# A change to a kernel

A Trainium2 kernel in raw Bass. Each change is traced through the code before it is run; then its result is given, and at the end why.

## The inputs

From the reference program:

~~~python
kernel_name = 'mk_adaln_ffn_d1_seqx_r8_3cc887'
~~~

The reference program's inputs, by name, type and shape:

~~~text
x: float32 [4, 256, 128]
cond_64: float32 [4, 64]
mask_BxS_bf1: bool [4, 256]
L0_cond_g_norm: float32 [128]
L0_cond_Wq: float32 [128, 1024]
L0_cond_Wkv: float32 [128, 128]
L0_cond_q_scale: float32 [64]
L0_cond_k_scale: float32 [64]
L0_cond_null_attn_bias: float32 [16]
L0_cond_w0: float32 [1, 128]
L0_cond_b0: float32 [128]
L0_cond_g0: float32 [128]
L0_cond_w1: float32 [128, 128]
L0_cond_b1: float32 [128]
L0_cond_g1: float32 [128]
L0_cond_w2: float32 [128, 16]
L0_cond_b2: float32 [16]
L0_cond_Wout: float32 [1024, 128]
L0_cond_g_out: float32 [128]
L0_ffn_n1_w: float32 [128]
L0_ffn_n2_w: float32 [128]
L0_ffn_wq: float32 [128, 128]
L0_ffn_wk: float32 [128, 128]
L0_ffn_wv: float32 [128, 128]
L0_ffn_wo: float32 [128, 128]
L0_ffn_qn_w: float32 [8]
L0_ffn_kn_w: float32 [8]
L0_ffn_gate_w: float32 [4, 128]
L0_ffn_e0_up: float32 [256, 128]
L0_ffn_e0_down: float32 [128, 256]
L0_ffn_e1_w1: float32 [256, 128]
L0_ffn_e1_w2: float32 [256, 128]
L0_ffn_e1_down: float32 [128, 256]
L0_ffn_e2_l1: float32 [256, 128]
L0_ffn_e2_l2: float32 [256, 256]
L0_ffn_e2_l3: float32 [256, 256]
L0_ffn_e2_l4: float32 [128, 256]
L0_ffn_e3_down: float32 [128, 128]
L0_ffn_e3_up: float32 [256, 128]
L0_ffn_e3_out: float32 [128, 256]
~~~

## The kernel

This version passes the check below. Parts that the changes do not touch are left out, as marked.

~~~python
from contextlib import ExitStack
import concourse.bass as bass
from concourse import mybir
F32 = mybir.dt.float32
BF16 = mybir.dt.bfloat16
U8 = mybir.dt.uint8
ALU = mybir.AluOpType
ACT = mybir.ActivationFunctionType
AX = mybir.AxisListType
P = 128
B, S, D = 4, 256, 128
T = S // P
H, DH = 16, 64
M = H // 2
HD = D // H
HID = 256
E = 4
SLOT = (0, 1, 0, 0, 1, 0)
PART_STEPS = 8
GATE_STEPS = 21
PROJECTED_AT = (0, 0, 3072, 1024)
OFF = 32
DN = D - OFF
KEYS = S + 1
GT = 3 * P
TW = GT + S
XS = 3 * P
EPS = 1.1920929e-07
FAR = 1e30
ROOM = 60.0
C_GN, C_N1, C_N2, C_QS, C_KS, C_NULL = range(6)
C_ALL = C_NULL + 1
R_GO, R_W0, R_B0, R_G0, R_B1, R_G1 = (D * i for i in range(6))
R_QS, R_KS = (6 * D + DH * i for i in range(2))
R_QN, R_KN = 6 * D + 2 * DH, 6 * D + 2 * DH + HD
R_ALL = R_KN + HD
A_KV, A_W1, A_W2 = 0, P, 2 * P
A_Q = A_W2 + H
A_O = A_Q + H * DH
A_ALL = A_O + M * D
W_QKV = 0
W_O = W_QKV + 3 * D
W_G = W_O + DN
# ... lines 44 to 51 left out
W_DN = W_U3 + HID
W_ALL = W_DN + E * 2 * DN
def adaln_ffn(nc, x_d, cols_d, rows_d, small_d, mask_d, wa_d, wb_d, out_d):
    with ExitStack() as ctx:
        def sb(name, shape, dt=F32):
            return ctx.enter_context(nc.sbuf_tensor(name, shape, dt))
        def ps(name, shape):
            return ctx.enter_context(nc.psum_tensor(name, shape, F32))
        def sem(name):
            return ctx.enter_context(nc.semaphore(name))
        table_d = nc.dram_tensor("bias_table", (H, TW), F32, kind="Internal").ap()
        zinv_d = nc.dram_tensor("softmax_inverse_sums", (B, P, S), F32, kind="Internal").ap()
# ... lines 64 to 69 left out
        wa = sb("wa", [P, A_ALL])
        wb = sb("wb", [P, W_ALL])
        ident = sb("ident", [P, P])
        sum_rows = sb("sum_rows", [P, 4, 32])
# ... lines 74 to 166 left out
        xfT = keys_space[:, 0:B * S].rearrange("p (b i) -> p b i", b=B)
        h0 = o_raw[:, 0:2, :]
        h1 = o_raw[:, 2:4, :]
        h2a = o_raw[:, 4:6, :]
        h2b = o_raw[:, 6:8, :]
        h2c = on[:, 0:2, :]
        h3a = on[:, 2, :]
        h3b = on[:, 3:5, :]
        th1 = on[:, 5:7, :]
        si1 = spread[:, 0:2, :]
        banks = ps("banks", [P, 4096])
        sc = banks[:, 0:2048]
        oa = banks[:, 2048:3072]
        tm = banks[:, 3072:4096]
        turned_bf = banks[:].bitcast(BF16)[:, 2048:4096]
        zb = tm[:, 0:512]
        mb = tm[:, 512:1024]
        hb2 = mb[:, 0:S]
        yo2 = zb[:, S:S + T * DN]
        names = """ld_x ld_cols ld_rows ld_small ld_mask ld_wa ld_wb
            consts zeroed cleared sums_cleared mask_ready shifts pos_ready
# ... lines 188 to 191 left out
            qk_chunk qk_x exp_done px_exp px_ready mult_done pv_done z_done o_evac
            zmax_done zinv_ready zinv_stored zinv_spread on_ready y_done y_parts y_stat y_var y_rstd y_norm x2_done
            r_stat r_var r_rstd h2_ready h2_turned hT2_ready qkv_done raw_ready sq2_ready s64_ready l64_ready r64_ready qkn_ready
            v2_done sq_x_ready p3_dve
            v2f_ready part_done parts_ready parts_turned operands2_ready qk2_chunk exp2_done pv2_done o2_evac o2_turned ao_ready ao_turned
            aoT_ready wo_done x3_done p4_dve
            f_stat f_var f_rstd f_ready f_turned xfT_ready gate_done lg_ready gate_w xs_ready gates
            gate_exp res_part u_done u_act silu_a h1_ready down_done stored""".split()
        s = {n: sem(n) for n in names}
        block = ctx.enter_context(nc.Block())
        def spread_from(dram, b, g, e):
            src = dram[b]
            return bass.AP(tensor=src.tensor, offset=src.offset + (2 * g + e) * S, ap=[[0, DH], [32 * S, 4], [1, S]])
        def tiles(a, b):
            return a[:, bass.ds(T * b, T)]
        def quarter(a, h):
            return a[:, 4 * h:4 * (h + 1)]
        def home(a, i):
            return a[:, T * (i % 2):T * (i % 2 + 1)]
        def slot(t):
            return banks[:, 1024 * (t % 3):1024 * (t % 3 + 1)]
        def halves(a, n):
            return a.rearrange("p (a c) -> p a c", a=n)
        @block.sync
        def _(sp):
            sp.dma_start(x[:], x_d.rearrange("(n p) d -> p n d", p=P)).then_inc(s["ld_x"], 16)
            sp.dma_start(rows[:], bass.AP(tensor=rows_d.tensor, offset=0, ap=[[0, P], [1, R_ALL]])).then_inc(s["ld_rows"], 16)
            sp.dma_start(cols[:], cols_d).then_inc(s["ld_cols"], 16)
            sp.dma_start(small[:], small_d).then_inc(s["ld_small"], 16)
            sp.dma_start(wa[:], wa_d).then_inc(s["ld_wa"], 16)
            sp.dma_start(mask_u8[:], mask_d).then_inc(s["ld_mask"], 16)
            sp.dma_start(wb[:], wb_d).then_inc(s["ld_wb"], 16)
            sp.wait_ge(s["table_ready"], 1)
            sp.dma_start(table_d, table[:]).then_inc(s["table_stored"], 16)
            sp.wait_ge(s["table_stored"], 16)
            for g in range(2):
                for e in range(2):
                    src = bass.AP(tensor=table_d.tensor, offset=(8 * g + e) * TW + 1, ap=[[1, P], [2 * TW, 4], [1, S]])
                    sp.dma_start(eb0[:, e, 4 * g:4 * g + 4], src).then_inc(s[f"windows_loaded_{g}"], 16)
            for e in range(2):
                for k in range(2):
                    src = bass.AP(tensor=table_d.tensor, offset=e * TW + P - 1, ap=[[2 * TW, 1], [2 * TW, M], [1, 1]])
                    sp.dma_start(ebx[k:k + 1, e, :, k:k + 1], src, allow_slow_non_contiguous=True).then_inc(s["bias_loaded"], 16)
# ... lines 235 to 248 left out
            with sp.Fori(0, B) as b:
                sp.wait_ge(s["res_part"], T * E * (b + 1))
                sp.dma_start(out_d.rearrange("(b n p) d -> p b n d", p=P, n=T)[:, b], tiles(x, b)).then_inc(s["stored"], 16)
            sp.wait_ge(s["stored"], 16 * B)
# ... lines 253 to 255 left out
            def step(ins):
                n[0] += 1
                ins.then_inc(s["zeroed"], 1)
                pool.wait_ge(s["zeroed"], n[0])
# ... lines 260 to 275 left out
            def rstd(var, eps, ve_, out, ready, done, count, base):
                pool.wait_ge(ready, base + 1)
                pool.tensor_tensor(ve_, var, eps[:, 0:var.shape[1]], ALU.add).then_inc(count, 1)
                pool.wait_ge(count, base + 1)
                pool.tensor_tensor(out, ve_, minus_half[:, 0:var.shape[1]], ALU.pow).then_inc(done, 1)
            def inverse_roots(ss, out, ready, i, done):
                pool.wait_ge(s[ready], i + 1)
                pool.tensor_tensor(out, ss, minus_half[:, 0:ss.shape[1]], ALU.pow).then_inc(s[done], 1)
            def query_roots(t):
                inverse_roots(qss[:, t], qin[:, t], "qss_ready", t, "qinv_ready")
            def later_windows(g):
                pool.wait_ge(s[f"windows_loaded_{g}"], 32)
                pool.tensor_copy(eb1[:, :, 4 * g:4 * g + 4], eb0[:, :, 4 * g:4 * g + 4, 0:P]).then_inc(s["windows_copied"], 1)
# ... lines 289 to 303 left out
            def last_normalised():
                b = B - 1
                pool.wait_ge(s["zinv_spread"], 64 * B)
                pool.wait_ge(s["o_evac"], 2 * B)
                pool.tensor_tensor(ob[b % 2][:], ob[b % 2][:], spread[:], ALU.mult).then_inc(s["on_ready"], 1)
            def rstd_of_y(b):
                rstd(mv[:, :, 1], ln_eps, ve[:], rs[:], s["y_stat"], s["y_rstd"], s["y_var"], b)
# ... lines 311 to 314 left out
            def group_rstd(i):
                rstd(sum_sq[:, 0:T], rms_eps, ve_rms[:, 0:T], rs_rms[:, 0:T], s["r_stat"], s["r_rstd"], s["r_var"], i)
            def values2_in_place(b):
                pool.wait_ge(s["v2_done"], b + 1)
                if b:
                    pool.wait_ge(s["pv2_done"], 2 * b)
                pool.tensor_copy(v2f[:, :, :, 0:HD], v2[:, b]).then_inc(s["v2f_ready"], 1)
# ... lines 322 to 339 left out
        def _(act):
            nc_ = nc.scalar
            def bias_tanh(layer):
                act.wait_ge(s["bias_tanh_in"], layer + 1)
                nc_.activation(ht, hb, ACT.Tanh, scale=0.5).then_inc(s["bias_tanh"], 1)
            def bias_table():
                act.wait_ge(s["bias_top"], 1)
                nc_.activation(table[:, P - 1:P - 1 + S], mb[0:H, S:2 * S], ACT.Exp, bias=top[:, 3:4])
                nc_.activation(null_row, zeros[0:H, :], ACT.Exp, bias=top[:, 0:1]).then_inc(s["table_ready"], 1)
            def keys_values_raw(b):
                act.wait_ge(s["kv_proj"], b + 1)
                nc_.copy(kvs[:, b, 0:P - 1], zb[:, 0:P - 1])
                nc_.copy(kvs[:, b, P:KEYS], zb[:, P:KEYS]).then_inc(s["kv_raw"], 1)
            def keys_values_tokens(b):
                act.wait_ge(s["kv_turned"], b + 1)
                nc_.copy(kvt[:, b].rearrange("p t c -> p (t c)"), zb[:, 0:XS]).then_inc(s["kvt_ready"], 1)
            def key_norms():
                act.wait_ge(s["kvt_ready"], B)
                nc_.activation(ksq, kvt[:].rearrange("p b t c -> p (b t) c")[:, :, 0:DH], ACT.Square).then_inc(s["ksq_ready"], 1)
            def key_roots():
                nc_.preload_act_table(ACT.Sqrt)
                act.wait_ge(s["kss_ready"], 1)
                nc_.activation(ksr[:], kss[:], ACT.Sqrt).then_inc(s["ksr_ready"], 1)
            def keys_out(b):
                act.wait_ge(s["k_turned"], b + 1)
                at = 512 * (b % 2)
                nc_.activation(kT[:, b], oa[:, at:at + 2 * P], ACT.Copy, scale=qk_scale[:, 0:1])
                for e in range(2):
                    r = slice(DH * e, DH * (e + 1))
                    last = nc_.activation(kx[r, b, e], oa[r, at + 2 * P:at + 2 * P + 2], ACT.Copy, scale=qk_scale[r, 0:1])
                last.then_inc(s["kt_ready"], 1)
            def query_squares(t):
                act.wait_ge(s["q_proj"], t + 1)
                if t > 1:
                    act.wait_ge(s["qss_raw"], t - 1)
                nc_.activation(qsq[t % 2], slot(t).rearrange("p (h d) -> p h d", h=H), ACT.Square).then_inc(s["qsq_ready"], 1)
            def queries_out(t):
                act.wait_ge(s["q_turned"], t + 1)
                b, i = divmod(t, T)
                nc_.copy(qt[:, b, :, P * i:P * (i + 1)], halves(tm, M)).then_inc(s["qt_ready"], 1)
            act.wait_ge(s["cleared"], 1)
# ... lines 381 to 416 left out
            def group_read(i):
                at = PROJECTED_AT[i]
                act.wait_ge(s["qkv_done"], i + 1)
                group = halves(banks[:, at:at + 512 * T], T)
                if i > 1:
                    act.wait_ge(s["qkn_ready"], i - 1)
                nc_.copy(home(qk_raw, i), group[:, :, 0:2 * D]).then_inc(s["raw_ready"], 1)
            def group_values(i):
                at = PROJECTED_AT[i]
                act.wait_ge(s["qkv_done"], i + 1)
                group = halves(banks[:, at:at + 512 * T], T)
                nc_.copy(v2[:, i].rearrange("p t h d -> p t (h d)"), group[:, :, 2 * D:3 * D]).then_inc(s["v2_done"], 1)
            def group_squares(i):
                act.wait_ge(s["raw_ready"], i + 1)
                if i:
                    act.wait_ge(s["s64_ready"], i)
                nc_.activation(sq2, home(qk_raw, i), ACT.Square).then_inc(s["sq2_ready"], 1)
            def group_roots(i):
                act.wait_ge(s["s64_ready"], i + 1)
                nc_.activation(home(l64, i), home(v64, i), ACT.Ln).then_inc(s["l64_ready"], 1)
                act.wait_ge(s["l64_ready"], i + 1)
                nc_.activation(home(r64, i), home(l64, i), ACT.Exp, scale=-0.5).then_inc(s["r64_ready"], 1)
            def weights(b, c):
                act.wait_ge(s["qk_chunk"], 6 * b + c + 1)
                if b:
                    act.wait_ge(s["z_done"], 2 * b - 1 + c // 3)
                k = c % 3 // 2
                nc_.activation(pb[c], sc[:, 1024 * (c % 2):1024 * (c % 2 + 1)], ACT.Exp,
                               bias=key_shift[:, b, k:k + 1]).then_inc(s["exp_done"], 1)
            def extra_weights(b):
                act.wait_ge(s["qk_x"], b + 1)
                if b:
                    act.wait_ge(s["z_done"], 2 * b)
                nc_.activation(px[0:2], mb[0:2, 0:32].rearrange("p (e m q) -> p e m q", e=2, m=M), ACT.Exp,
                               bias=key_shift[0:2, b, 2:3]).then_inc(s["px_exp"], 1)
            def evacuate(b, g):
                act.wait_ge(s["pv_done"], 2 * b + g + 1)
                if b > 1:
                    act.wait_ge(s["y_done"], b - 1)
                nc_.copy(ob[b % 2][:, 4 * g:4 * g + 4], halves(oa, 4)).then_inc(s["o_evac"], 1)
            weights(0, 0)
            weights(0, 1)
# ... lines 459 to 475 left out
            def chunk2(b, c):
                nc_.activation(pb[c], sc[:, 1024 * SLOT[c]:1024 * (SLOT[c] + 1)], ACT.Exp, bias=shift2[:, 3:4]).then_inc(s["exp2_done"], 1)
            def evacuate2(b, g):
                nc_.copy(o2s[:, g], oa[:, 512 * g:512 * (g + 1)]).then_inc(s["o2_evac"], 1)
            def turned(b):
                act.wait_ge(s["ao_turned"], b + 1)
                nc_.copy(aoT[:], tm[:, 0:S]).then_inc(s["aoT_ready"], 1)
# ... lines 483 to 550 left out
            act.wait_ge(s["qk2_chunk"], 23)
            chunk2(3, 4)
            act.wait_ge(s["qk2_chunk"], 24)
            chunk2(3, 5)
            def gate_exponential(h):
                act.wait_ge(s["gates"], GATE_STEPS * h + 7)
                nc_.activation(quarter(ga[2], h), quarter(lg, h), ACT.Exp).then_inc(s["gate_exp"], 1)
            act.wait_ge(s["pv2_done"], 7)
            act.wait_ge(s["o2_turned"], 3)
            evacuate2(3, 1)
            turned(2)
            act.wait_ge(s["pv2_done"], 8)
            evacuate2(3, 0)
            gate_exponential(0)
            def unit(b, n, out, func=ACT.Gelu, scale=1.0, width=512):
                act.wait_ge(s["u_done"], 8 * b + n + 1)
                src = sc[:, 512 * (n % 4):512 * (n % 4) + width]
                nc_.activation(out, src if width < 512 else halves(src, 2), func, scale=scale).then_inc(s["u_act"], 1)
            def first_units(b):
                unit(b, 0, h2a)
                unit(b, 1, h3a, width=S)
                act.wait_ge(s["down_done"], 2 * b)
                unit(b, 2, h0)
                unit(b, 3, h2b)
            def tanh_unit(b):
                unit(b, 4, th1, ACT.Tanh, 0.5)
            def last_units(b):
                unit(b, 6, h3b)
                unit(b, 7, h2c)
            nc_.preload_act_table(ACT.Gelu)
            first_units(0)
            tanh_unit(0)
            turned(B - 1)
            last_units(0)
            first_units(1)
            tanh_unit(1)
            last_units(1)
            nc_.preload_act_table(ACT.Exp)
            gate_exponential(1)
            nc_.preload_act_table(ACT.Gelu)
            with act.Fori(2, B) as b:
                first_units(b)
                tanh_unit(b)
                last_units(b)
        @block.vector
        def _(dve):
            v = nc.vector
            n = [0]
            def step(ins):
                n[0] += 1
                ins.then_inc(s["bias_dve"], 1)
                dve.wait_ge(s["bias_dve"], n[0])
            def row(r, width=D):
                return rows[:, r:r + width]
            def bias_stats():
                for t in range(T):
                    last = v.bn_stats(bst[:, t], hb[:, t])
                step(last)
                for t in range(T):
                    last = v.bn_aggr(bmv[:, t], bst[:, t])
                last.then_inc(s["bias_var"], 1)
            def bias_norm(layer, gain):
                dve.wait_ge(s["bias_rstd"], layer + 1)
                for t in range(T):
                    last = v.tensor_scalar(hb[:, t], hb[:, t], bmv[:, t, 0:1], brs[:, t:t + 1], ALU.subtract, ALU.mult)
                step(last)
                v.tensor_tensor(hb, hb, row(gain)[:, None, :].to_broadcast([P, T, D]), ALU.mult).then_inc(s["bias_tanh_in"], 1)
            def bias_silu(layer):
                dve.wait_ge(s["bias_tanh"], layer + 1)
                v.scalar_tensor_tensor(hb, ht, 1.0, hb, ALU.add, ALU.mult).then_inc(s["bias_turn_in"], 1)
            def bias_transposed(layer):
                dve.wait_ge(s["bias_turned"], layer + 1)
                v.tensor_scalar(hT[:], mb[:, 0:S], 0.5, None, ALU.mult).then_inc(s["bias_hT"], 1)
            def transposed(h):
                dve.wait_ge(s["xt_done"], h + 1)
                gain = cols[:, C_GN:C_GN + 1]
                src = halves(sc[:, 512 * h:512 * (h + 1)], T)
                dst = xk[:, T * h:T * (h + 1)]
                v.tensor_scalar(dst[:, :, 0:P - 1], src[:, :, P - 2::-1], gain, None, ALU.mult)
                v.tensor_scalar(dst[:, :, P:S], src[:, :, S - 2:P - 2:-1], gain, None, ALU.mult)
                v.tensor_scalar(dst[:, :, S:KEYS], src[:, :, S - 1:S], gain, None, ALU.mult)
                v.tensor_scalar(xb[:, T * h:T * (h + 1)], src, gain, None, ALU.mult).then_inc(s["xb_ready"], 1)
            def key_sums():
                dve.wait_ge(s["ksq_ready"], 1)
                part = kss[:].rearrange("p b t -> p (b t)")
                v.tensor_reduce(part[:, :, None], ksq, AX.X, ALU.add).then_inc(s["kss_raw"], 1)
                dve.wait_ge(s["kss_raw"], 1)
                v.tensor_scalar(part, part, 1e-24, None, ALU.max).then_inc(s["kss_ready"], 1)
            def keys_scaled():
                dve.wait_ge(s["ksr_ready"], 1)
                v.reciprocal(kin[:], ksr[:]).then_inc(s["kinv_ready"], 1)
                dve.wait_ge(s["kinv_ready"], 1)
                n = 3 * B
                v.tensor_tensor(kn, kvt[:].rearrange("p b t c -> p (b t) c")[:, :, None, 0:DH].to_broadcast([P, n, 2, DH]),
                                kin[:].rearrange("p b t -> p (b t)")[:, :, None, None].to_broadcast([P, n, 2, DH]), ALU.mult).then_inc(s["kn_ready"], 1)
            def query_sums(t):
                dve.wait_ge(s["qsq_ready"], t + 1)
                v.tensor_reduce(qss[:, t, :, None], qsq[t % 2], AX.X, ALU.add).then_inc(s["qss_raw"], 1)
                dve.wait_ge(s["qss_raw"], t + 1)
                v.tensor_scalar(qss[:, t], qss[:, t], 1e-24, None, ALU.max).then_inc(s["qss_ready"], 1)
            def queries_scaled(t):
                dve.wait_ge(s["qinv_ready"], t + 1)
                if t > 1:
                    dve.wait_ge(s["q_turned"], t - 1)
                v.tensor_tensor(qn[t % 2].rearrange("p (h d) -> p h d", h=H), slot(t).rearrange("p (h d) -> p h d", h=H),
                                qin[:, t, :, None].to_broadcast([P, H, DH]), ALU.mult).then_inc(s["qn_ready"], 1)
            def x_stats(h):
                for t in range(4 * h, 4 * (h + 1)):
                    last = v.bn_stats(st_x[:, t], x[:, t])
                last.then_inc(s["x_parts"], 1)
                dve.wait_ge(s["x_parts"], h + 1)
                for t in range(4 * h, 4 * (h + 1)):
                    last = v.bn_aggr(mv_x[:, t], st_x[:, t])
                last.then_inc(s["x_stat"], 1)
            def x_centred(h):
                dve.wait_ge(s["x_rstd"], h + 1)
                for t in range(4 * h, 4 * (h + 1)):
                    v.tensor_scalar(xc[:, t], x[:, t], mv_x[:, t, 0:1], rs_x[:, t:t + 1], ALU.subtract, ALU.mult).then_inc(s["xc_ready"], 1)
            def bias_first():
                dve.wait_ge(s["ld_rows"], 16)
                dve.wait_ge(s["pos_ready"], 1)
                for t in range(T):
                    last = v.scalar_tensor_tensor(hb[:, t], row(R_W0), pos[:, t:t + 1], row(R_B0), ALU.mult, ALU.add)
                step(last)
                bias_stats()
            def bias_second():
                dve.wait_ge(s["bias_mm1"], 1)
                step(v.tensor_tensor(hb, halves(mb[:, S:2 * S], T), row(R_B1)[:, None, :].to_broadcast([P, T, D]), ALU.add))
                bias_stats()
            def bias_maximum():
                dve.wait_ge(s["ld_small"], 16)
                dve.wait_ge(s["bias_mm2"], 1)
                v.tensor_reduce(top[:, 0:1], mb[0:H, S:2 * S], AX.X, ALU.max)
                step(v.tensor_tensor(top[:, 1:2], small[:, 1:2], small[:, 0:1], ALU.subtract))
                step(v.tensor_tensor(top[:, 2:3], top[:, 0:1], top[:, 1:2], ALU.max))
                v.tensor_scalar(top[:, 3:4], top[:, 2:3], -1.0, None, ALU.mult)
                v.tensor_tensor(top[:, 0:1], top[:, 1:2], top[:, 2:3], ALU.subtract).then_inc(s["bias_top"], 1)
            def shifts():
                dve.wait_ge(s["ld_mask"], 16)
                v.tensor_copy(mask[:], mask_u8[:]).then_inc(s["mask_ready"], 1)
                for sh, (rq, rk, width), bound in ((shift1, (R_QS, R_KS, DH), 8.0), (shift2, (R_QN, R_KN, HD), HD ** 0.5)):
                    for i, r in enumerate((rq, rk)):
                        last = v.tensor_reduce(sh[:, i:i + 1], row(r, width), AX.X, ALU.max, apply_absolute_value=True)
                    step(last)
# ... lines 695 to 742 left out
            def square_sums(first, n, stat):
                part = x2[:, first:first + n]
                v.tensor_tensor(sq_x[:, 0:n], part, part, ALU.mult).then_inc(s["sq_x_ready"], 1)
                n_sq[0] += 1
                dve.wait_ge(s["sq_x_ready"], n_sq[0])
                v.tensor_reduce(sum_sq[:, 0:n, None], sq_x[:, 0:n], AX.X, ALU.add).then_inc(stat, 1)
            def over_rms(first, n, ready):
                v.tensor_tensor(xc[:, first:first + n], x2[:, first:first + n], rs_rms[:, 0:n, None].to_broadcast([P, n, D]),
                                ALU.mult).then_inc(ready, 1)
            def group_sums(i):
                dve.wait_ge(s["x2_done"], i + 1)
                square_sums(T * i, T, s["r_stat"])
            def group_scaled(i):
                dve.wait_ge(s["r_rstd"], i + 1)
                over_rms(T * i, T, s["h2_ready"])
            def group_gain(i):
                dve.wait_ge(s["h2_turned"], i + 1)
                v.tensor_scalar(hT2[:, S * (i % 2):S * (i % 2 + 1)], hb2, cols[:, C_N1:C_N1 + 1], D ** 0.5, ALU.mult, ALU.mult).then_inc(s["hT2_ready"], 1)
            def group_head_sums(i):
                dve.wait_ge(s["sq2_ready"], i + 1)
                v.tensor_reduce(home(s64, i), sq2.rearrange("p t (h d) -> p t h d", d=HD), AX.X, ALU.add).then_inc(s["p3_dve"], 1)
                dve.wait_ge(s["p3_dve"], 4 * i + 1)
                v.tensor_scalar(home(v64, i), home(s64, i), 1.0 / HD, EPS, ALU.mult, ALU.add).then_inc(s["s64_ready"], 1)
# ... lines 766 to 780 left out
            def weigh(b, c):
                g, k = divmod(c, 3)
                dve.wait_ge(s["exp_done"], 6 * b + c + 1)
                if k < 2:
                    p, w = pb[c].rearrange("p (e m i) -> p e m i", e=2, m=2), eb0[:, :, 4 * g + 2 * k:4 * g + 2 * k + 2]
                else:
                    p, w = pb[c].rearrange("p (e m i) -> p e m i", e=2, m=4), eb1[:, :, 4 * g:4 * g + 4]
                v.tensor_tensor(p, p, w, ALU.mult).then_inc(s["mult_done"], 1)
            def weigh_extra(b):
                dve.wait_ge(s["px_exp"], b + 1)
                v.tensor_tensor(px[0:2], px[0:2], ebx[:], ALU.mult).then_inc(s["px_ready"], 1)
            def normalised(b):
                dve.wait_ge(s["zinv_spread"], 64 * (b + 1))
                dve.wait_ge(s["o_evac"], 2 * (b + 1))
                v.tensor_tensor(ob[b % 2][:], ob[b % 2][:], spread[:], ALU.mult).then_inc(s["on_ready"], 1)
            def inverse_sums(b):
                dve.wait_ge(s["z_done"], 2 * b + 2)
                v.tensor_scalar(zmx[:], zb[:, 0:S], 1e-37, None, ALU.max).then_inc(s["zmax_done"], 1)
                dve.wait_ge(s["zmax_done"], b + 1)
                if b:
                    dve.wait_ge(s["zinv_stored"], 16 * b)
                v.reciprocal(zin[:], zmx[:]).then_inc(s["zinv_ready"], 1)
            def stats_y(b):
                dve.wait_ge(s["y_done"], b + 1)
                for t in range(T):
                    last = v.bn_stats(st[:, t], mb[:, S + D * t:S + D * (t + 1)])
                last.then_inc(s["y_parts"], 1)
                dve.wait_ge(s["consts"], 1)
                dve.wait_ge(s["y_parts"], b + 1)
                for t in range(T):
                    last = v.bn_aggr(mv[:, t], st[:, t])
                last.then_inc(s["y_stat"], 1)
            def scaled_y(b):
                dve.wait_ge(s["y_rstd"], b + 1)
                for t in range(T):
                    last = v.tensor_scalar(yn[:, t], mb[:, S + D * t:S + D * (t + 1)], mv[:, t, 0:1], rs[:, t:t + 1], ALU.subtract, ALU.mult)
                last.then_inc(s["y_norm"], 1)
                dve.wait_ge(s["y_norm"], b + 1)
                v.tensor_tensor(tiles(x2, b), yn[:], row(R_GO)[:, None, :].to_broadcast([P, T, D]), ALU.mult).then_inc(s["x2_done"], 1)
            def norm_y(b):
                stats_y(b)
                scaled_y(b)
            def split(b):
# ... lines 824 to 826 left out
                def part(ins):
                    ins.then_inc(s["part_done"], 1)
                    n[0] += 1
                    return n[0]
                def after(i):
                    dve.wait_ge(s["part_done"], PART_STEPS * b + i)
                def times(a, n):
                    return a[:, :, None, :].to_broadcast([P, T * H, n, HD])
                dve.wait_ge(s["parts_turned"], 2 * b)
                k_scaled = part(v.tensor_tensor(kg, k, gain2[:, None, :].to_broadcast([P, T * H, HD]), ALU.mult))
# ... lines 837 to 852 left out
            def operands_out(b, g):
                dve.wait_ge(s["parts_turned"], 2 * b + g + 1)
                v.tensor_copy(qkT2[:, :, 4 * g:4 * g + 4], turned_bf.rearrange("p (w m i) -> p w m i", w=2, m=4)).then_inc(s["operands2_ready"], 1)
            def weighted_outputs(b):
                dve.wait_ge(s["o2_turned"], b + 1)
                view = tm.rearrange("p (n r k) -> p n r k", n=2 * 4, r=4)
                v.reciprocal(rz2[:], view[:, :, :, HD:HD + 1]).then_inc(s["p4_dve"], 1)
                dve.wait_ge(s["p4_dve"], b + 2)
                v.tensor_tensor(ao[:].rearrange("p t (g r d) -> p (t g) r d", g=4, r=4), view[:, :, :, 0:HD],
                                rz2[:].to_broadcast([P, 2 * 4, 4, HD]), ALU.mult).then_inc(s["ao_ready"], 1)
            def add_attention(b):
                dve.wait_ge(s["wo_done"], b + 1)
                v.tensor_tensor(tiles(x2, b)[:, :, OFF:D], tiles(x2, b)[:, :, OFF:D],
                                halves(yo2, T), ALU.add).then_inc(s["x3_done"], 1)
            weigh(0, 0)
            weigh(0, 1)
# ... lines 869 to 880 left out
            def weigh_with_group(b, i):
                stats_y(i)
                weigh(b, 2)
                scaled_y(i)
                group_sums(i)
                weigh(b, 3)
                group_scaled(i)
                weigh(b, 4)
                group_gain(i)
                weigh(b, 5)
# ... lines 891 to 928 left out
            split(3)
            weighted_outputs(1)
            operands_out(3, 0)
            operands_out(3, 1)
            add_attention(1)
            def gate_norm(h):
                dve.wait_ge(s["x3_done"], 2 * h + 2)
                square_sums(4 * h, 4, s["f_stat"])
                dve.wait_ge(s["f_rstd"], h + 1)
                over_rms(4 * h, 4, s["f_ready"])
            def gate_gain(h, turned):
                dve.wait_ge(s["f_turned"], h + 1)
                v.tensor_scalar(xfT[:, 2 * h:2 * h + 2], halves(turned, 2), cols[:, C_N2:C_N2 + 1], D ** 0.5, ALU.mult, ALU.mult).then_inc(s["xfT_ready"], 1)
            def gate_logits(h, logits):
                dve.wait_ge(s["gate_done"], h + 1)
                v.tensor_copy(quarter(lg, h), halves(logits, 4)).then_inc(s["lg_ready"], 1)
            def silu_expert(b):
                dve.wait_ge(s["u_act"], 7 * b + 5)
                v.scalar_tensor_tensor(si1, th1, 1.0, halves(sc[:, 0:512], 2), ALU.add, ALU.mult).then_inc(s["silu_a"], 1)
                dve.wait_ge(s["silu_a"], b + 1)
                dve.wait_ge(s["u_done"], 8 * b + 6)
                dve.wait_ge(s["down_done"], 2 * b)
                v.tensor_tensor(h1, si1, halves(sc[:, 512:1024], 2), ALU.mult).then_inc(s["h1_ready"], 1)
            m = [0]
            def gate(ins):
                m[0] += 1
                ins.then_inc(s["gates"], 1)
                dve.wait_ge(s["gates"], m[0])
            NT = 4
            def gate_inputs(h):
                dve.wait_ge(s["lg_ready"], h + 1)
                clean, num, _, _, _, isn = (quarter(t, h) for t in ga)
                logits, top1 = quarter(lg, h), quarter(g1[0], h)
                gate(v.tensor_scalar(num, logits, 3.4028235e38, -3.4028235e38, ALU.min, ALU.max))
                gate(v.tensor_tensor(isn.bitcast(mybir.dt.int32), logits, logits, ALU.is_equal))
                gate(v.memset(clean, 0.0))
                gate(v.copy_predicated(clean, isn.bitcast(mybir.dt.int32), num))
                gate(v.tensor_reduce(top1, clean, AX.X, ALU.max))
                gate(v.tensor_tensor(num, clean, top1[:, :, None].to_broadcast([P, NT, E]), ALU.subtract))
                gate(v.tensor_copy(logits, num))
            def gate_weights(h):
                dve.wait_ge(s["gate_exp"], h + 1)
                clean, num, prob, sel, share, _ = (quarter(t, h) for t in ga)
                total, whole, inverse = (quarter(g1[i], h) for i in range(3))
                above, equal, first = (quarter(t, h) for t in gc)
                gate(v.tensor_reduce(whole, prob, AX.X, ALU.add))
                gate(v.reciprocal(inverse, whole))
                gate(v.tensor_tensor(sel, prob, inverse[:, :, None].to_broadcast([P, NT, E]), ALU.mult))
                mine = sel[:, :, :, None].to_broadcast([P, NT, E, E])
                other = sel[:, :, None, :].to_broadcast([P, NT, E, E])
                before = tri[:, None, :, :].to_broadcast([P, NT, E, E])
                gate(v.tensor_tensor(above, other, mine, ALU.is_gt))
                gate(v.tensor_tensor(equal, other, mine, ALU.is_equal))
                gate(v.tensor_tensor(first, equal, before, ALU.mult))
                gate(v.tensor_tensor(equal, above, first, ALU.add))
                gate(v.tensor_reduce(num, equal, AX.X, ALU.add))
                gate(v.scalar_tensor_tensor(clean, num, 2.0, sel, ALU.is_lt, ALU.mult))
                gate(v.tensor_reduce(total, clean, AX.X, ALU.add))
                gate(v.tensor_scalar(whole, total, 1e-8, None, ALU.add))
                gate(v.reciprocal(inverse, whole))
                gate(v.tensor_tensor(share, clean, inverse[:, :, None].to_broadcast([P, NT, E]), ALU.mult))
                gate(v.tensor_scalar(share[:, :, 1:2], share[:, :, 1:2], 0.5, None, ALU.mult))
                assert m[0] == GATE_STEPS * (h + 1)
            wts = ga[4]
            def add_experts(b):
                for t in range(T):
                    dve.wait_ge(s["down_done"], 2 * b + t + 1)
                    for i in range(E):
                        dst = x[:, T * b + t, OFF:D]
                        last = v.scalar_tensor_tensor(dst, oa[:, 512 * t + DN * i:512 * t + DN * (i + 1)],
                                                      wts[:, T * b + t, i:i + 1], dst, ALU.mult, ALU.add)
                        last.then_inc(s["res_part"], 1)
                        dve.wait_ge(s["res_part"], T * E * b + E * t + i + 1)
            gate_norm(0)
            weighted_outputs(2)
            gate_gain(0, sc[:, 1024:1536])
            gate_logits(0, sc[:, 1536:1536 + 4 * E])
            gate_inputs(0)
            add_attention(2)
            gate_weights(0)
            weighted_outputs(3)
            silu_expert(0)
            add_attention(3)
            gate_norm(1)
            dve.wait_ge(s["xs_ready"], 1)
            add_experts(0)
            gate_gain(1, zb)
            silu_expert(1)
            gate_logits(1, mb[:, 0:4 * E])
            gate_inputs(1)
            add_experts(1)
            gate_weights(1)
            dve.wait_ge(s["xs_ready"], 2)
            with dve.Fori(2, B) as b:
# ... lines 1023 to 1025 left out
        def _(pe):
            mm, turn = nc.tensor.matmul, nc.tensor.transpose
            def bias_turn(layer):
                pe.wait_ge(s["bias_turn_in"], layer + 1)
                for t in range(T):
                    last = turn(mb[:, D * t:D * (t + 1)], hb[:, t], ident[:])
                last.then_inc(s["bias_turned"], 1)
            def keys_values(b):
                pe.wait_ge(s["xb_ready"], b // 2 + 1)
                if b:
                    pe.wait_ge(s["kvt_ready"], b)
                mm(zb[:, 0:KEYS], wa[:, A_KV:A_KV + 2 * DH], xk[:, b], start=True, stop=True).then_inc(s["kv_proj"], 1)
            def turn_keys_values(b):
                pe.wait_ge(s["kv_raw"], b + 1)
                for t, first in enumerate((0, P, S - 1)):
                    last = turn(zb[:, P * t:P * (t + 1)], kvs[:, b, first:first + P], ident[:])
                last.then_inc(s["kv_turned"], 1)
            def turn_keys(b):
                if b < 2:
                    pe.wait_ge(s["kn_ready"], 1)
                    pe.wait_ge(s["qn_ready"], 6)
                else:
                    pe.wait_ge(s["kt_ready"], b - 1)
                for t in range(3):
                    last = turn(oa[:, 512 * (b % 2) + P * t:512 * (b % 2) + P * (t + 1)], kn[:, 3 * b + t].rearrange("p e d -> p (e d)"), ident[:])
                last.then_inc(s["k_turned"], 1)
            def queries(t):
                b, i = divmod(t, T)
                if t > 2:
                    pe.wait_ge(s["qn_ready"], t - 2)
                for k in range(2):
                    last = mm(slot(t)[:, 512 * k:512 * (k + 1)], xb[:, b, P * i:P * (i + 1)], wa[:, A_Q + 512 * k:A_Q + 512 * (k + 1)], start=True, stop=True)
                last.then_inc(s["q_proj"], 1)
            def turn_queries(t):
                pe.wait_ge(s["qn_ready"], t + 1)
                if t:
                    pe.wait_ge(s["qt_ready"], t)
                else:
                    pe.wait_ge(s["table_ready"], 1)
                for m in range(M):
                    last = turn(tm[:, P * m:P * (m + 1)], qn[t % 2][:, P * m:P * (m + 1)], ident[:])
                last.then_inc(s["q_turned"], 1)
# ... lines 1068 to 1078 left out
            for t in range(T):
                last = mm(mb[:, S + D * t:S + D * (t + 1)], hT[:, P * t:P * (t + 1)], wa[:, A_W1:A_W1 + D], start=True, stop=True)
            last.then_inc(s["bias_mm1"], 1)
            pe.wait_ge(s["xb_ready"], 2)
# ... lines 1083 to 1092 left out
            pe.wait_ge(s["bias_hT"], 2)
            mm(mb[0:H, S:2 * S], wa[:, A_W2:A_W2 + H], hT[:], start=True, stop=True).then_inc(s["bias_mm2"], 1)
            turn_keys_values(3)
            queries(3)
# ... lines 1097 to 1109 left out
            def scores(b, c):
                g, k = divmod(c, 3)
                if 6 * b + c < 2:
                    pe.wait_ge(s["qn_ready"], 2 * B - 1 + c)
                else:
                    pe.wait_ge(s["exp_done"], 6 * b + c - 1)
                for e in range(2):
# ... lines 1117 to 1122 left out
                    out = sc[:, 1024 * (c % 2) + 512 * e:1024 * (c % 2) + 512 * (e + 1)]
                    last = mm(out.rearrange("p (m i) -> p m i", m=rhs.shape[1]), lhs, rhs, start=True, stop=True)
                last.then_inc(s["qk_chunk"], 1)
            def extra_scores(b):
                if b > 2:
                    pe.wait_ge(s["y_norm"], b - 2)
                elif b == 0:
                    pe.wait_ge(s["qt_ready"], 2 * B)
                for e in range(2):
                    last = mm(mb[0:2, 16 * e:16 * (e + 1)].rearrange("p (m q) -> p m q", q=2), kx[:, b, e],
                              qt[:, b, :, P - 1:S:P], start=True, stop=True)
                last.then_inc(s["qk_x"], 1)
            def values(b, g):
# ... lines 1136 to 1142 left out
                for k in range(2):
                    for part in range(3):
                        for e in range(2):
                            out = oa[DH * e:DH * (e + 1), 512 * k:512 * (k + 1)]
                            by_pair = out.rearrange("p (m i) -> p m i", m=2)
                            if part == 0:
# ... lines 1149 to 1151 left out
                            else:
                                out, rhs = by_pair[:, :, P - 1:S:P], px[:, e, 4 * g + 2 * k:4 * g + 2 * k + 2]
                            last = mm(out, vn[:, b, part], rhs, start=(part == 0), stop=(part == 2))
                last.then_inc(s["pv_done"], 1)
            def sums(b, g):
                if g == 0 and b:
                    pe.wait_ge(s["zmax_done"], b)
                elif g == 0:
                    pe.wait_ge(s["qt_ready"], 2 * B)
                late = pb[3 * g + 2].rearrange("p (e m i) -> p e m i", e=2, m=4)
                for e in range(2):
                    for part in range(3):
                        for r in range(4):
# ... lines 1165 to 1169 left out
                            else:
                                out, rhs = out[:, P - 1:S:P], px[:, e, 4 * g + r]
                            last = mm(out, sum_rows[:, 2 * g + e], rhs, start=(g == 0 and e == 0 and part == 0),
                                      stop=(g == 1 and e == 1 and part == 2), skip_group_check=True)
                last.then_inc(s["z_done"], 1)
            def out_product(b):
                pe.wait_ge(s["on_ready"], b + 1)
                for t in range(T):
                    for m in range(M):
                        last = mm(mb[:, S + D * t:S + D * (t + 1)], ob[b % 2][:, m, P * t:P * (t + 1)],
                                  wa[:, A_O + D * m:A_O + D * (m + 1)], start=(m == 0), stop=(m == M - 1))
                last.then_inc(s["y_done"], 1)
            def turn2(i):
                pe.wait_ge(s["h2_ready"], i + 1)
                for t in range(T):
                    last = turn(hb2[:, D * t:D * (t + 1)], xc[:, T * i + t], ident[:])
                last.then_inc(s["h2_turned"], 1)
            def project2(i):
                at = PROJECTED_AT[i]
                pe.wait_ge(s["hT2_ready"], i + 1)
                for t in range(T):
                    last = mm(banks[:, at + 512 * t:at + 512 * t + 3 * D], hT2[:, S * (i % 2) + P * t:S * (i % 2) + P * (t + 1)],
                              wb[:, W_QKV:W_QKV + 3 * D], start=True, stop=True)
                last.then_inc(s["qkv_done"], 1)
            pe.wait_ge(s["qt_ready"], T)
# ... lines 1195 to 1199 left out
            def turn_parts(b, g):
                pe.wait_ge(s["parts_ready"], b + 1)
                for w in range(2):
                    by_token = parts[:, w].rearrange("p (t h) s d -> p t (h s d)", t=T)
                    for m in range(4):
                        for t in range(T):
                            at = 1024 * w + S * m + P * t
                            last = turn(turned_bf[:, at:at + P], by_token[:, t, P * (4 * g + m):P * (4 * g + m + 1)], ident_bf[:])
                last.then_inc(s["parts_turned"], 1)
# ... lines 1209 to 1245 left out
            def turn_outputs(b):
                pe.wait_ge(s["o2_evac"], 2 * (b + 1))
                if b:
                    pe.wait_ge(s["x3_done"], b)
                for t in range(T):
                    for k in range(4):
                        last = turn(tm[:, 512 * t + P * k:512 * t + P * (k + 1)], o2s[:, k // 2, S * (k % 2) + P * t:S * (k % 2) + P * (t + 1)], ident[:])
                last.then_inc(s["o2_turned"], 1)
            def turn_back(b):
                pe.wait_ge(s["ao_ready"], b + 1)
                for t in range(T):
                    last = turn(tm[:, P * t:P * (t + 1)], ao[:, t], ident[:])
                last.then_inc(s["ao_turned"], 1)
            def out_product2(b):
                pe.wait_ge(s["aoT_ready"], b + 1)
                for t in range(T):
                    last = mm(yo2[:, DN * t:DN * (t + 1)], aoT[:, P * t:P * (t + 1)], wb[:, W_O:W_O + DN], start=True, stop=True)
                last.then_inc(s["wo_done"], 1)
            def attend_with_group(b, i):
                scores(b, 2)
                scores(b, 3)
                scores(b, 4)
                values(b, 0)
                scores(b, 5)
                turn2(i)
                sums(b, 0)
                pe.wait_ge(s["ld_wb"], 16)
                pe.wait_ge(s["exp_done"], 6 * b + 5)
                project2(i)
# ... lines 1275 to 1397 left out
            def gate_turns(h, turned):
                pe.wait_ge(s["f_ready"], h + 1)
                for t in range(4):
                    last = turn(turned[:, D * t:D * (t + 1)], xc[:, 4 * h + t], ident[:])
                last.then_inc(s["f_turned"], 1)
            def gate_logits(h, logits):
                pe.wait_ge(s["xfT_ready"], h + 1)
                for t in range(4):
                    last = mm(logits[:, E * t:E * (t + 1)], xfT[:, 2 * h + t // 2, P * (t % 2):P * (t % 2 + 1)], wb[:, W_G:W_G + E],
                              start=True, stop=True)
                last.then_inc(s["gate_done"], 1)
# ... lines 1409 to 1417 left out
            def layer(n, w, src, outs=2):
                chunks = len(src)
                for o in range(outs):
                    for i, part in enumerate(src):
                        last = mm(sc[:, 512 * (n % 4) + S * o:512 * (n % 4) + S * (o + 1)],
                                  wb[:, w + HID * i + P * o:w + HID * i + P * (o + 1)], part, start=(i == 0), stop=(i == chunks - 1))
                last.then_inc(s["u_done"], 1)
            def layer_0(b):
                pe.wait_ge(s["silu_a"], b)
                layer(0, W_L1, [xfT[:, b]])
            def layer_1(b):
                pe.wait_ge(s["h1_ready"], b)
                layer(1, W_D3, [xfT[:, b]], 1)
            def layer_2(b):
                pe.wait_ge(s["u_act"], 7 * b)
                layer(2, W_E0, [xfT[:, b]])
            def layer_3(b):
                pe.wait_ge(s["u_act"], 7 * b + 1)
                layer(3, W_L2, [h2a[:, 0], h2a[:, 1]])
            def layer_4(b):
                layer(4, W_E11, [xfT[:, b]])
            def layer_5(b):
                pe.wait_ge(s["u_act"], 7 * b + 2)
                layer(5, W_E12, [xfT[:, b]])
            def layer_6(b):
                pe.wait_ge(s["u_act"], 7 * b + 3)
                layer(6, W_U3, [h3a])
            def layer_7(b):
                pe.wait_ge(s["u_act"], 7 * b + 4)
                layer(7, W_L3, [h2b[:, 0], h2b[:, 1]])
            def first_layers(b):
                layer_0(b)
                layer_1(b)
                layer_2(b)
                layer_3(b)
            def last_layers(b):
                layer_4(b)
                layer_5(b)
                layer_6(b)
                layer_7(b)
            def down(b):
                pe.wait_ge(s["h1_ready"], b + 1)
                pe.wait_ge(s["u_act"], 7 * b + 6)
                pe.wait_ge(s["res_part"], T * E * b)
                for t in range(T):
                    for i, h in ((0, h0), (1, h1), (3, h3b), (2, h2c)):
                        if t == 0 and i == 2:
                            pe.wait_ge(s["u_act"], 7 * b + 7)
                        for k in range(2):
                            w = W_DN + (2 * i + k) * DN
                            last = mm(oa[:, 512 * t + DN * i:512 * t + DN * (i + 1)], h[:, k, P * t:P * (t + 1)], wb[:, w:w + DN],
                                      start=(k == 0), stop=(k == 1))
                    last.then_inc(s["down_done"], 1)
            layer_0(0)
            layer_1(0)
            turn_outputs(3)
            layer_2(0)
            pe.wait_ge(s["lg_ready"], 1)
            layer_3(0)
            layer_4(0)
            turn_back(3)
            layer_5(0)
            layer_6(0)
            out_product2(3)
            layer_7(0)
            down(0)
            first_layers(1)
            gate_turns(1, zb)
            last_layers(1)
            gate_logits(1, mb[:, 0:4 * E])
            down(1)
            with pe.Fori(2, B) as b:
                first_layers(b)
                last_layers(b)
                down(b)
def kernel(**a):
    import numpy as np
    from concourse import bacc
    from concourse.bass_utils import run_bass_kernel_spmd
    a = {k: np.asarray(v) for k, v in a.items()}
    c = {k[len("L0_cond_"):]: v for k, v in a.items() if k.startswith("L0_cond_")}
    f = {k[len("L0_ffn_"):]: v for k, v in a.items() if k.startswith("L0_ffn_")}
    cond = a["cond_64"]
    def chunks(w):
        return np.concatenate([w[i:i + P] for i in range(0, w.shape[0], P)], axis=1)
    cols = np.stack([c["g_norm"], f["n1_w"], f["n2_w"], np.tile(c["q_scale"], 2), np.tile(c["k_scale"], 2),
                     np.concatenate([cond[0], cond[1]])], axis=1)
    rows = np.concatenate([c["g_out"], c["w0"][0], c["b0"], c["g0"], c["b1"], c["g1"], c["q_scale"], c["k_scale"],
                           f["qn_w"], f["kn_w"]])[None]
    wa = np.concatenate([c["Wkv"], c["w1"], c["w2"], c["Wq"], chunks(c["Wout"])], axis=1)
    downs = [chunks(f[n][OFF:].T) for n in ("e0_down", "e1_down", "e2_l4", "e3_out")]
    wb = np.concatenate([f["wq"].T, f["wk"].T, f["wv"].T, f["wo"][OFF:].T, f["gate_w"].T, f["e0_up"].T, f["e1_w1"].T,
                         f["e1_w2"].T, f["e2_l1"].T, chunks(f["e2_l2"].T), chunks(f["e2_l3"].T), f["e3_down"].T,
                         f["e3_up"].T] + downs, axis=1)
    assert wa.shape[1] == A_ALL and wb.shape[1] == W_ALL and rows.shape[1] == R_ALL
    told = a["mask_BxS_bf1"]
    mask = np.zeros((P, B, 3), told.dtype)
# ... lines 1515 to 1518 left out
    arrays = {"x": a["x"].reshape(B * S, D), "cols": cols, "rows": rows, "small": np.stack([c["b2"], c["null_attn_bias"]], axis=1),
              "mask": mask, "wa": wa, "wb": wb}
    arrays = {f"in_{k}": np.ascontiguousarray(v) for k, v in arrays.items()}
    nc = bacc.Bacc("TRN2", target_bir_lowering=False, num_devices=1)
    ins = [nc.dram_tensor(k, v.shape, mybir.dt.from_np(v.dtype), kind="ExternalInput").ap() for k, v in arrays.items()]
    out = nc.dram_tensor("out", (B * S, D), F32, kind="ExternalOutput").ap()
    adaln_ffn(nc, *ins, out)
    r = run_bass_kernel_spmd(nc, [arrays], core_ids=[0])
    return r.results[0]["out"].reshape(B, S, D)
~~~

## The check

Each version is built for the chip and then run in the instruction-level simulator with its race detector on. The run must end, and the outputs must be finite and agree with the reference within bounds. A version can fail by a data race, a semaphore race, a deadlock, NaN or inf, wrong values, a read of memory that it has not written, or a refusal by the build. The simulator fills memory that was never written with NaN and refuses most reads of bytes that still belong to an earlier tile.

## Change 1, to the kernel above

~~~diff
--- before.py
+++ after.py
@@ -210,6 +210,8 @@
             return a[:, T * (i % 2):T * (i % 2 + 1)]
         def slot(t):
             return banks[:, 1024 * (t % 3):1024 * (t % 3 + 1)]
+        def expert_sums(t, n):
+            return banks[:, 2048 + 1024 * t + 512 * n:2048 + 1024 * t + 512 * (n + 1)]
         def halves(a, n):
             return a.rearrange("p (a c) -> p a c", a=n)
         @block.sync
@@ -569,7 +571,7 @@
             def first_units(b):
                 unit(b, 0, h2a)
                 unit(b, 1, h3a, width=S)
-                act.wait_ge(s["down_done"], 2 * b)
+                act.wait_ge(s["down_done"], 2 * T * b)
                 unit(b, 2, h0)
                 unit(b, 3, h2b)
             def tanh_unit(b):
@@ -947,7 +949,7 @@
                 v.scalar_tensor_tensor(si1, th1, 1.0, halves(sc[:, 0:512], 2), ALU.add, ALU.mult).then_inc(s["silu_a"], 1)
                 dve.wait_ge(s["silu_a"], b + 1)
                 dve.wait_ge(s["u_done"], 8 * b + 6)
-                dve.wait_ge(s["down_done"], 2 * b)
+                dve.wait_ge(s["down_done"], 2 * T * b)
                 v.tensor_tensor(h1, si1, halves(sc[:, 512:1024], 2), ALU.mult).then_inc(s["h1_ready"], 1)
             m = [0]
             def gate(ins):
@@ -992,13 +994,15 @@
             wts = ga[4]
             def add_experts(b):
                 for t in range(T):
-                    dve.wait_ge(s["down_done"], 2 * b + t + 1)
-                    for i in range(E):
+                    for k, i in enumerate((0, 1, 3, 2)):
+                        n, j = divmod(k, 2)
+                        if j == 0:
+                            dve.wait_ge(s["down_done"], 2 * T * b + 2 * t + n + 1)
                         dst = x[:, T * b + t, OFF:D]
-                        last = v.scalar_tensor_tensor(dst, oa[:, 512 * t + DN * i:512 * t + DN * (i + 1)],
+                        last = v.scalar_tensor_tensor(dst, expert_sums(t, n)[:, DN * j:DN * (j + 1)],
                                                       wts[:, T * b + t, i:i + 1], dst, ALU.mult, ALU.add)
                         last.then_inc(s["res_part"], 1)
-                        dve.wait_ge(s["res_part"], T * E * b + E * t + i + 1)
+                        dve.wait_ge(s["res_part"], T * E * b + E * t + k + 1)
             gate_norm(0)
             weighted_outputs(2)
             gate_gain(0, sc[:, 1024:1536])
@@ -1455,19 +1459,22 @@
                 layer_5(b)
                 layer_6(b)
                 layer_7(b)
-            def down(b):
+            def down(b, added=0):
                 pe.wait_ge(s["h1_ready"], b + 1)
                 pe.wait_ge(s["u_act"], 7 * b + 6)
                 pe.wait_ge(s["res_part"], T * E * b)
                 for t in range(T):
-                    for i, h in ((0, h0), (1, h1), (3, h3b), (2, h2c)):
-                        if t == 0 and i == 2:
-                            pe.wait_ge(s["u_act"], 7 * b + 7)
-                        for k in range(2):
-                            w = W_DN + (2 * i + k) * DN
-                            last = mm(oa[:, 512 * t + DN * i:512 * t + DN * (i + 1)], h[:, k, P * t:P * (t + 1)], wb[:, w:w + DN],
-                                      start=(k == 0), stop=(k == 1))
-                    last.then_inc(s["down_done"], 1)
+                    if t and added:
+                        pe.wait_ge(s["x3_done"], added)
+                    for n, pair in enumerate((((0, h0), (1, h1)), ((3, h3b), (2, h2c)))):
+                        for j, (i, h) in enumerate(pair):
+                            if t == 0 and i == 2:
+                                pe.wait_ge(s["u_act"], 7 * b + 7)
+                            for k in range(2):
+                                w = W_DN + (2 * i + k) * DN
+                                last = mm(expert_sums(t, n)[:, DN * j:DN * (j + 1)], h[:, k, P * t:P * (t + 1)], wb[:, w:w + DN],
+                                          start=(k == 0), stop=(k == 1))
+                        last.then_inc(s["down_done"], 1)
             layer_0(0)
             layer_1(0)
             turn_outputs(3)
@@ -1480,11 +1487,13 @@
             layer_6(0)
             out_product2(3)
             layer_7(0)
-            down(0)
+            down(0, B)
             first_layers(1)
+            pe.wait_ge(s["res_part"], T * E)
             gate_turns(1, zb)
             last_layers(1)
             gate_logits(1, mb[:, 0:4 * E])
+            pe.wait_ge(s["lg_ready"], 2)
             down(1)
             with pe.Fori(2, B) as b:
                 first_layers(b)
~~~

### Trace

1. Hunks in order.
 - New helper `expert_sums(t, n)`: columns 2048+1024t+512n, 512 wide. (0,0) is bank 4, (0,1) bank 5, (1,0) bank 6 (`zb`), (1,1) bank 7 (`mb`).
 - `first_units` (ACT): the `down_done` threshold goes from 2b to 2Tb = 4b.
 - `silu_expert` (DVE): same threshold change.
 - `add_experts` (DVE): expert order becomes 0, 1, 3, 2; one `down_done` wait per pair; sources in banks 4 to 7; `res_part` wait counts k.
 - `down` (PE): parameter `added`, an `x3_done` wait before t=1, two experts per bank, `down_done` per pair.
 - PE calls: `down(0, B)`, `res_part` wait of 8 before `gate_turns(1, zb)`, `lg_ready` wait of 2 before `down(1)`.

2. Shapes. Each expert output is DN = 96 columns, so a bank holds columns 0:96 and 96:192, inside 512. The highest column is 2048+1024+512+192 = 3776, below 4096. Each matmul output stays in one bank. The STT has one PSUM tensor (expert sum), one SBUF tensor (`dst`) and a `[P,1]` SBUF scalar, which respects the one-PSUM-tensor limit of VectorE.

3. Accumulation groups. In bank 4, expert 0 runs k=0 with `start`, then k=1 with `stop`; expert 1 then starts at columns 96:192. The second start clears the bank's written bits but not the data, per the Trainium skill's PSUM page. Expert 0 takes no further matmul, so its sum survives. The pair `(3, h3b), (2, h2c)` behaves alike in banks 5 and 7.

4. Does the reader find each expert where the writer put it? Writer: n=0 has j=0 expert 0, j=1 expert 1; n=1 has j=0 expert 3, j=1 expert 2. Reader: `enumerate((0, 1, 3, 2))` with `divmod(k, 2)` gives k=0 (0,0) i=0; k=1 (0,1) i=1; k=2 (1,0) i=3; k=3 (1,1) i=2. They match, and `wts[..., i:i + 1]` and `w = W_DN + (2 * i + k) * DN` both use i. Only the fp32 summation order changes.

5. Counts of `down_done`. A `down(b)` adds one per (t, n): 4 per batch, always from PE. The reader waits for 4b+2t+n+1: b=0 gives 1, 2, 3, 4; b=1 gives 5 to 8; b=3 ends at 16. Each increment sits on the last matmul of its pair, and matmuls complete in program order. ACT before `unit(b, 2, h0)` waits 4b, the end of `down(b-1)`, so h0, h1, h3b and h2c are free to rewrite. DVE before h1 waits the same. All printed `down_done` waits are scaled. In the loops 4b stays a linear expression of b, as 7b and 8b are.

6. Counts of `res_part`. DVE adds 8 per batch; the local wait is 8b+4t+k+1, so at b=0 it runs 1 to 8, and at b=3, 25 to 32. Every increment has one following wait, so `dst` is updated read-after-write in order. The store waits 8(b+1), matching.

7. Are banks 4 and 5 free at `down(0)` t=0? `turn_outputs(3)` earlier on PE waits `o2_evac` >= 8, covering both ACT evacuations of `oa`. Bank 5 is now written sooner than with t=1, but that wait covers it as well. DVE reads bank 4 after count 1 while PE writes bank 5: different banks, so no collision.

8. Is bank 6 free at `down(0)` t=1? Its recent users are `turn_back(3)`, whose output ACT reads in `turned(B - 1)`, then `out_product2(3)` writing `yo2` at zb columns 256:448, read by `add_attention(3)`. PE waited `aoT_ready` 4 before the product. The new `pe.wait_ge(s["x3_done"], added)` waits 4, and `x3_done` rises once per `add_attention`, so 4 means batch 3's read has completed. Bank 6 is free.

9. Is bank 7 free at that point? `turn_outputs(3)` wrote it, `weighted_outputs(3)` read both halves on DVE, and its `ao_ready` 4 was awaited in `turn_back(3)`. Half 0's gate logits go to `sc`, not `mb`. No printed reader of bank 7 remains outstanding.

10. Can the `x3_done` wait form a cycle? DVE reaches `add_attention(3)` after `gate_weights(0)`, `weighted_outputs(3)` and `silu_expert(0)`. The last needs `u_act` 5 and `u_done` 6, produced by layers 4 and 5 ahead of `down(0)` on PE; `gate_weights(0)` needs the ACT exponential issued before `first_units(0)`. `wo_done` 4 comes from `out_product2(3)`, also before `down(0)`. No edge depends on t=1 of `down(0)`.

11. Next user of bank 6: `gate_turns(1, zb)`. The DVE reads of t=1 sums in banks 6 and 7 belong to `add_experts(0)`. PE now waits `res_part` >= 8, the last of them. Does that deadlock? `add_experts(0)` precedes `gate_gain(1, zb)` on DVE, and needs `down_done` 4, `xs_ready` 1 and `gate_norm(1)`. `down_done` 4 is already issued; `gate_norm(1)` needs `x3_done` 4 and the Pool's `f_rstd`, neither derived from PE's later turns. The producer of `xs_ready` is in left-out lines; nothing printed ties its first increment to `gate_turns(1)`. ACT meanwhile can run `unit(1, 0)`, giving `u_act` 8 for `layer_3(1)`.

12. PE's `first_layers(1)` stands before that wait. It writes only `sc`, banks 0 to 3, while DVE reads banks 4 to 7. `layer_0(1)` waits `silu_a` 1, `layer_1(1)` waits `h1_ready` 1; both come from `silu_expert(0)`, before `add_experts(0)`. No collision or cycle follows.

13. `down(1)` t=1 overwrites banks 6 and 7. The bank 6 reader is `gate_gain(1, zb)`, whose `xfT_ready` 2 is awaited inside PE's `gate_logits(1, ...)`. The bank 7 reader is DVE `gate_logits(1, mb[:, 0:4 * E])`, which signals `lg_ready` 2, now awaited before `down(1)`. Cycle test: DVE goes `gate_gain(1)`, `silu_expert(1)`, `gate_logits(1)`. `silu_expert(1)` needs `u_act` 12, `u_done` 14 and `down_done` 4; layers 4 and 5 of batch 1 are in `last_layers(1)`, before PE's logits. DVE's copy needs `gate_done` 2, issued before the PE wait. It closes.

14. ACT for batch 1: `first_units(1)` waits `down_done` 4, supplied by `down(0)`. `gate_exponential(1)` needs gates 28, from `gate_inputs(1)`, which DVE runs before `add_experts(1)`. Then ACT enters b=2 and waits `down_done` 8, from `down(1)`, whose needs `h1_ready` 2, `u_act` 13 and 14 and `res_part` 8 are all met earlier.

15. Loop trips b=2 and b=3. `added` is 0, so no `x3_done` wait is emitted. `down(2)` waits `res_part` 16 before touching banks 4 to 7, meaning all of batch 1's reads are finished; `down(3)` waits 24. `silu_expert(3)` and `unit(3, 2)` wait 12, reached by `down(2)`. No printed gate or attention code uses banks 6 and 7 any more. The DVE loop body is left out, but its printed helpers have consistent counts.

16. Weighing. The riskiest new access is `down(0)` writing bank 6 at t=1 beside `add_attention(3)`; `pe.wait_ge(s["x3_done"], added)` with 4 closes it. Bank reuse by the second gate half is closed by the `res_part` 8 and `lg_ready` 2 waits. Mapping and counts agree. What stays open is the unseen producer of `xs_ready` and any unseen `down_done` wait. The forecast is that the version passes.

Verdict before the run: it passes the check (chance of passing: 92 in 100).

### Result

The version passed the check. It also gave the right result on a Trainium2 chip.

## Why change 1 passed

A near version failed with a data race:

~~~text
PsumBankConflict: PSUM bank conflict (core 0): PE WRITE(banks) and the earlier DVE READ(banks) both use PSUM bank 6, partitions 0-31, and nothing orders them: the earlier instruction is DVE instruction #296 and engine PE is only synchronized with DVE instructions through #295.
Prior Instruction I-1213 : DVE TensorTensor wait:S[wo_done]>=4 out=[dt.float32@x2_set+800:[[1024, 128], [128, 2], [1, 96]]] in=[dt.float32@x2_set+800:[[1024, 128], [128, 2], [1, 96]], dt.float32@banks_set+3328:[[4096, 128], [1, 192]]] op=AluOpType.add  update:S[x3_done]++1
[cut]
~~~

From that version to this one:

~~~diff
--- before.py
+++ after.py
@@ -1460,9 +1460,11 @@
                 layer_6(b)
                 layer_7(b)
-            def down(b):
+            def down(b, added=0):
                 pe.wait_ge(s["h1_ready"], b + 1)
                 pe.wait_ge(s["u_act"], 7 * b + 6)
                 pe.wait_ge(s["res_part"], T * E * b)
                 for t in range(T):
+                    if t and added:
+                        pe.wait_ge(s["x3_done"], added)
                     for n, pair in enumerate((((0, h0), (1, h1)), ((3, h3b), (2, h2c)))):
                         for j, (i, h) in enumerate(pair):
@@ -1486,5 +1488,5 @@
             out_product2(3)
             layer_7(0)
-            down(0)
+            down(0, B)
             first_layers(1)
             pe.wait_ge(s["res_part"], T * E)
~~~

The easiest place to break is bank 6 at t=1 of `down(0)`. `out_product2(3)` writes `yo2`, columns 3328 to 3519 of `banks`, and `add_attention(3)` reads them on DVE before raising `x3_done` to 4. `expert_sums(1, 0)` starts at column 3072, in the same bank.

In the near version `down(0)` has no wait for that read. The message names the pair: a DVE `TensorTensor` add reading `banks_set+3328`, update `S[x3_done]++1`, against a PE write to bank 6, with PE synchronized only through DVE #295 and the read being #296. `down(0, B)` adds `pe.wait_ge(s["x3_done"], added)` with 4 before t=1. The write columns 3072 to 3263 miss the read's bytes, so the fault is the shared bank. The Trainium skill's PSUM page gives the rule: guard by bank and quadrant, not by address.

The kernel before the change was protected differently: `down` wrote only `oa`, and the next PE write of bank 6, `gate_turns(1, zb)`, waited for `f_ready` 2, which follows `gate_norm(1)` and its wait for `x3_done` 4. Later reuse is held by `pe.wait_ge(s["res_part"], T * E)` and `pe.wait_ge(s["lg_ready"], 2)`. Versions without those two waits: not run.

The trace in hindsight. The forecast was right. Step 8 decided it: it found the read of `yo2` in bank 6 and the `x3_done` 4 that orders it, the same pair the near version's message names. Step 10 shows that the wait closes no cycle, and steps 11 and 13 cover the second reuse of banks 6 and 7.



Step 11 left the producer of `xs_ready` open, and step 15 the DVE loop body; both are in left-out lines. The passing run settles that no deadlock arises there and that no unseen `down_done` count breaks the result. The chip run gave the right result separately.

To carry over. When matmul outputs move into a PSUM bank that another engine read earlier, find that bank's last reader on every engine, even at disjoint columns, and check that the writer waits for its completion before the first write. Then check that the awaited reader does not itself depend on the delayed write.
